# A change to a kernel

A Trainium2 kernel in raw Bass. Each change is traced through the code before it is run; then its result is given, and at the end why.

## The inputs

From the reference program:

~~~python
kernel_name = 'mk_early_fusion_d1_tok_img768_r4_15b259'
~~~

The reference program's inputs, by name, type and shape:

~~~text
x: float32 [32, 224, 224, 3]
txt: float32 [32, 77, 192]
L0_tok_W: float32 [192, 768]
L0_tok_b: float32 [192]
L0_tok_cls_token: float32 [1, 1, 192]
L0_tok_pos_embed: float32 [1, 197, 192]
L0_attn_Wq: float32 [192, 192]
L0_attn_bq: float32 [192]
L0_attn_Wk: float32 [192, 192]
L0_attn_bk: float32 [192]
L0_attn_Wv: float32 [192, 192]
L0_attn_bv: float32 [192]
L0_attn_Wo: float32 [192, 192]
L0_attn_bo: float32 [192]
L0_ffn_Wsc: float32 [192, 4]
L0_ffn_bsc: float32 [4]
L0_ffn_W1c: float32 [4, 192, 768]
L0_ffn_b1c: float32 [4, 768]
L0_ffn_W2c: float32 [4, 768, 192]
L0_ffn_b2c: float32 [4, 192]
L0_ffn_Wsu: float32 [192, 4]
L0_ffn_bsu: float32 [4]
L0_ffn_W1u: float32 [4, 192, 768]
L0_ffn_b1u: float32 [4, 768]
L0_ffn_W2u: float32 [4, 768, 192]
L0_ffn_b2u: float32 [4, 192]
~~~

## The kernel

This version passes the check below. Parts that the changes do not touch are left out, as marked.

~~~python
from contextlib import ExitStack
import numpy as np
import concourse.bass as bass
from concourse import mybir
F32 = mybir.dt.float32
BF16 = mybir.dt.bfloat16
F32R = mybir.dt.float32r
U32 = mybir.dt.uint32
ALU = mybir.AluOpType
ACT = mybir.ActivationFunctionType
AX = mybir.AxisListType
P = 128
B = 32
D = 192
NPATCH, NTXT = 196, 77
S = 1 + NPATCH + NTXT
# ... lines 17 to 19 left out
TXT1 = P - IMG1
TL = S - 2 * P
NG = B // 4
KC = 96
EC = 6
EPS = 1e-5
BIG = -1e30
SCALE = 0.25
NE = 8
FF = 768
NX = 4
N = B * S
CAP = N // NX
COLS = 2 * B + NG
FLAT = 3 * B
UNIT = 9
ROWS = 256
CT = (N + NX * (ROWS - 1)) // ROWS
UT = (N - CAP + NX * (ROWS - 1)) // ROWS
FIXED = -(-N // ROWS)
DEPTH = 4
TILES = -(-(CT + UT) // DEPTH) * DEPTH
RN = CT * ROWS
FC = FF // P
W1O, B1O, W2O, B2O = 0, 2 * FF, 2 * FF + FC, 2 * FF + FC + FC * D
WCOLS = B2O + D
DX = 2 * P
# ... lines 47 to 53 stand in the diff
CONSTS = dict(valid=COLS, ids=COLS, away=COLS, seg=NX * COLS, seg9=NX * UNIT, seg96=NX * FLAT, quarter=4, rank=NX, base=2 * NX,
              kth=KTH, tile=TILES, rows=TILES, lane=1, one=2 * NX)
CWIDTH = sum(CONSTS.values())
STEADY = [("PV1", 4), ("PV2", 4), ("E0", 0), ("X", 1), ("E1", 0), ("V0", 1), ("QK0", 1), ("UT0", 4), ("UT1", 4), ("QK1", 1),
          ("KQt0", "1"), ("KQt1", "1"), ("X2", 5), ("V1", 1), ("PV0", 3), ("XTt", "0"), ("ATt", "8"), ("RTt", "10"), ("UTt", "7"),
          ("AT", 4), ("RT", 5), ("RK", "12"), ("QKt", "0"), ("X2t", "9"), ("KQ0", 1), ("KQ1", 1), ("MT", 2), ("Vt", "0"), ("KQ2", 1), ("WO", 4),
# ... lines 60 to 74 stand in the diff
GEN, RND = ordinals(STEADY), ordinals(ROUNDS)
RORDER = list(RND)
class Turn:
# ... lines 78 to 83 stand in the diff
        self.consts = sb("route_consts", [P, CWIDTH])
        self.c, at = {}, 0
        for name, n in CONSTS.items():
            self.c[name] = self.consts[:, at:at + n]
            at += n
        self.before = sb("before", [P, P])
        self.ones = sb("ones", [P, P])
        self.ident = sb("ident", [P, P])
        self.by_token = sb("by_token", [P, COLS, NE])
        self.OH = sb("OH", [P, 2, NX, COLS])
        self.key = sb("key", [P, NX, COLS])
        self.pmax = sb("pmax", [P, COLS, 2])
        self.meta = sb("meta", [P, 2, COLS, 2])
        self.pos = sb("pos", [P, 2, COLS], U32)
        self.cnt = sb("cnt", [P, NX])
        self.counts = sb("counts", [P, 2 * NX])
        self.more = sb("more", [P, 2 * NX, KTH])
        self.nt = sb("nt", [P, 2 * NX])
        self.skip = sb("skip", [P, 2 * NX])
        self.first = sb("first", [P, 2 * NX])
        self.used = sb("used", [P, 2 * NX + 1])
        self.past = sb("past", [P, EARLY, NX - 1])
        self.tex = sb("tex", [P, EARLY])
        self.wrow = sb("wrow", [P, TILES], U32)
        self.lrow = sb("lrow", [P, TILES], U32)
        self.srow = sb("srow", [P, CT - FIXED], U32)
        self.stage = sb("stage", [P, 2, GROUP, RW])
        self.pad = sb("pad", [P, RW])
        self.padpos = sb("padpos", [P, 2, NX], U32)
class Handed:
    def __init__(self, sem):
        self.sorted_out = [sem(f"sorted_out{i}") for i in range(2)]
# ... lines 116 to 124 left out
def place_tiles(dve, K, done, ne, lo, hi, past, moved, tex, start):
# ... lines 126 to 135 left out
    if start:
        done(dve.scalar_tensor_tensor(tex, bc(K.used[:, 0:1], [P, m]), float(ROWS), tex, ALU.mult, ALU.add))
    done(dve.tensor_tensor(K.lrow[:, lo:hi], tex, C["rows"][:, at], ALU.add))
def send_ids(pool, K, list_d, kind, c, sent):
    pool.indirect_dma_start(list_d[:, :], bass.IndirectOffsetOnAxis(K.pos[:, kind, c:c + 1], 0), K.meta[:, kind, c, :],
                            None, bounds_check=ROWS + NX * RN - 1, oob_is_err=False).then_inc(sent, 16)
def send_pad(pool, K, sorted_d, half, e, sent):
    pool.indirect_dma_start(sorted_d[:, :], bass.IndirectOffsetOnAxis(K.padpos[:, half, e:e + 1], 0), K.pad[:],
                            None, bounds_check=NX * RN - 1, oob_is_err=False).then_inc(sent, 16)
def staged_by(n):
    return sum(16 * (GROUP if m % GROUP < GROUP - 1 else GROUP + 3) for m in range(n % 2, n + 1, 2))
def prepare(pool, K, H, n):
    half, cs = n % 2, slice(GROUP * n, GROUP * n + GROUP)
    if n >= 2:
        pool.wait_ge(H.sorted_out[half], 16 * GROUP * (n // 2))
    pool.wait_ge(H.pos_ready, n // GROUP + 1)
    pool.tensor_copy(K.stage[:, half, :, RC], K.meta[:, 0, cs, 0]).then_inc(H.ready, 1)
    pool.tensor_copy(K.stage[:, half, :, RC + 1], K.c["ids"][:, cs]).then_inc(H.ready, 1)
def send_staged(pool, K, H, sorted_d, n, k):
    half = n % 2
    pool.wait_ge(H.staged[half], staged_by(n))
    pool.wait_ge(H.ready, 2 * n + 2)
    send_row(pool, K, sorted_d, K.stage[:, half, k, :], GROUP * n + k, H.sorted_out[half])
def load_stage(sp, K, H, rows_d, n):
    u, part = divmod(n, GROUP)
    half = n % 2
    if n >= 2:
        sp.wait_ge(H.sorted_out[half], 16 * GROUP * (n // 2))
    for k in range(GROUP):
        at = GROUP * part + k
        if at < UNIT - 1:
            sp.dma_start(K.stage[:, half, k, 0:RC],
                         rows_d[4 * u + at // 2, at % 2 * P:(at % 2 + 1) * P, :]).then_inc(H.staged[half], 16)
        else:
            for q in range(4):
                sp.dma_start(K.stage[SLOT * q:SLOT * q + TL, half, k, 0:RC], rows_d[4 * u + q, 2 * P:S, :]).then_inc(H.staged[half], 16)
# ... lines 172 to 174 left out
def attention(nc, block, sem, H, A, K, rows_d, sorted_d, list_d, out):
    ctx = ExitStack()
    with ctx:
# ... lines 178 to 183 left out
        ident, by_token, C = K.ident, K.by_token, K.c
# ... lines 185 to 229 left out
        attt = sb("attt", [P, D])
        atttT = sb("atttT", [KC + 1, 2, P])
        xn2t = sb("xn2t", [P, DX])
        x2tT = sb("x2tT", [KC + 1, 2, P])
# ... lines 234 to 251 left out
        g_filled = sems("g_filled", 4)
        g_emptied = sems("g_emptied", 4)
        r_filled, r_emptied = sem("r_filled"), sem("r_emptied")
        capped_set, capped_read = sem("capped_set"), sem("capped_read")
        steps = sem("steps")
# ... lines 257 to 266 left out
        xn2_ready, xn2t_ready = sem("xn2_ready"), sem("xn2t_ready")
# ... lines 268 to 278 left out
        def bank(use, i):
            return GEN[use, i] % 4
        def nth(use, i):
            return GEN[use, i] // 4 + 1
# ... lines 283 to 288 left out
        def staging(t):
            u, part = divmod(t - 13, 4)
            return GROUP * u + part if 0 <= u < NG - 1 and part < GROUP else None
        @block.sync
        def _(sp):
# ... lines 294 to 300 left out
            for t in map(Turn, range(TURNS)):
                n = staging(t.t + 1)
                if n is not None:
                    if n < 2:
                        sp.wait_ge(stage_set, 1)
                    if n % GROUP == 0:
                        u = n // GROUP
# ... lines 308 to 311 left out
                if t.t == 0:
# ... lines 313 to 326 left out
                    sp.dma_start(list_d[0:ROWS, :].rearrange("(p t) c -> p (t c)", p=P), nobody[:, 0:4]).then_inc(padded, 16)
                    for e in range(NX):
                        sp.dma_start(list_d[ROWS + e * RN:ROWS + (e + 1) * RN, :].rearrange("(p t) c -> p (t c)", p=P),
# ... lines 330 to 333 left out
                elif t.t + 1 < B:
                    sp.wait_ge(g_emptied[bank("E1", t.t - 1)], nth("E1", t.t - 1))
# ... lines 336 to 341 left out
                if t.t % 4 == 1 and g < NG:
# ... lines 343 to 345 left out
                if t.tail[9] is not None:
# ... lines 347 to 349 left out
                    sp.wait_ge(g_emptied[bank("WOt", g)], nth("WOt", g))
# ... lines 351 to 353 left out
                if t.end is not None:
                    b = t.end
                    if b >= 2:
                        sp.wait_ge(rows_out[b % 2], stored(b - 2))
                    sp.wait_ge(g_emptied[bank("WO", b)], nth("WO", b))
# ... lines 359 to 362 left out
                if t.mid is not None:
                    b = t.mid
                    sp.wait_ge(g_emptied[bank("MT", b)], nth("MT", b))
# ... lines 366 to 371 left out
                if t.tail[9] is not None:
                    g = t.tail[9]
                    sp.wait_ge(xn2t_ready, g + 1)
                    for k in range(4):
                        sp.dma_start(rows_d[4 * g + k, 2 * P:S, 0:DX], xn2t[lanes(k), :]).then_inc(tails_out, 16)
            for p in range(2):
                sp.wait_ge(rows_out[p], 48 * (B // 2))
            sp.wait_ge(tails_out, 192 * NG)
            sp.wait_ge(padded, 16 * (1 + NX + 2))
            sp.wait_ge(pos_ready, NG + 2)
            sp.sem_inc(H.left, 1)
        @block.tensor
        def _(pe):
            pe.wait_ge(first_in, 16 * len(first))
            def fill(use, i):
                if nth(use, i) > 1:
                    pe.wait_ge(g_emptied[bank(use, i)], nth(use, i) - 1)
                return G[bank(use, i)]
            def filled(use, i, mm):
                mm.then_inc(g_filled[bank(use, i)], 1)
            def have(use, i):
                pe.wait_ge(g_emptied[bank(use, i)], nth(use, i))
# ... lines 394 to 408 left out
            def turn_tokens(use, i, src, tiles):
                g = fill(use, i)
                for c in range(2):
                    for k in range(tiles):
                        x = src[:, k, c * KC:(c + 1) * KC] if tiles > 1 else src[:, c * KC:(c + 1) * KC]
                        mm = pe.transpose(g[0:KC, (c * tiles + k) * P:(c * tiles + k + 1) * P], x, ident[:])
                filled(use, i, mm)
# ... lines 416 to 420 left out
            def project_out(b):
                have("AT", b)
                g = fill("WO", b)
# ... lines 424 to 427 left out
                filled("WO", b, mm)
            def route(use, i, xTs, tiles):
                g = fill(use, i)
                for k in range(tiles):
                    o = g[:, k * NE:(k + 1) * NE]
                    pe.matmul(o, xTs[:, 0, tok(k)], w_r[0:KC + 1, 0, :], start=True, stop=False)
                    mm = pe.matmul(o, xTs[0:KC, 1, tok(k)], w_r[0:KC, 1, :], start=False, stop=True)
                filled(use, i, mm)
# ... lines 436 to 470 left out
                    for i in range(GH):
                        rows = slice(SLOT * i, SLOT * (i + 1))
                        mm = pe.matmul(R[:, i, at:at + n], q[rows, JG + j, klo:klo + P], q[rows, j, qlo:qlo + n],
                                       start=True, stop=True, skip_group_check=True)
                mm.then_inc(r_filled, 1)
            def values(b, j):
                pt = PT[(JG * b + j) % 2]
                pe.wait_ge(masked, JG * b + j + 1)
                g = fill(f"PV{j}", b)
                for k, (lo, n, at) in enumerate(((0, S, 0), (P, S - P, S), (2 * P, TL, 2 * S - P))):
                    for i in range(GH):
                        v = V[b % 4][:, k, GH * j + i, :] if k < 2 else Vt[b // 4 % 2][b % 4][:, GH * j + i, :]
                        mm = pe.matmul(g[SLOT * i:SLOT * (i + 1), lo:S], v, pt[:, i, at:at + n], start=(k == 0), stop=(k == 2),
                                       tile_position=(0, SLOT * i), skip_group_check=True)
                filled(f"PV{j}", b, mm)
            def rank(u):
                pe.wait_ge(oh_ready, u + 1)
                g, n = fill("RK", u), NX * UNIT
                mine = K.OH[:, 0, :, u * UNIT:(u + 1) * UNIT]
                pe.matmul(g[:, 0:n], K.before[:], mine, start=True, stop=True)
                filled("RK", u, pe.matmul(g[:, n:2 * n], K.ones[:], mine, start=True, stop=True))
            def turn_values(use, i, src, cols):
                g = fill(use, i)
                for j in range(JG):
                    mm = pe.transpose(g[:, j * P:(j + 1) * P], src[:, j, cols], ident[:])
                filled(use, i, mm)
# ... lines 497 to 502 stand in the diff
                    maxs(t.mid, 0)
                if t.fin is not None:
                    values(t.fin, 1)
                    values(t.fin, 2)
                if t.new is not None:
                    embed(t.new, 0)
                if t.at is not None:
                    scores(t.at, 0)
                if t.pre is not None:
                    pe.wait_ge(xn_ready, t.pre + 1)
                    turn_tokens("X", t.pre, xn, 2)
                if t.new is not None:
                    embed(t.new, 1)
                if t.mid is not None:
                    maxs(t.mid, 1)
                if t.pre is not None:
                    have("X", t.pre)
                    project("V0", t.pre, xnT, w_qkv, 0, slice(2 * D, 3 * D))
                    project("QK0", t.pre, xnT, w_qkv, 0, slice(0, 2 * D))
                if t.at is not None:
                    scores(t.at, 1)
                if t.fin is not None:
                    for j in range(JG):
                        have(f"PV{j}", t.fin)
                    turn_values("UT0", t.fin, Usb[t.fin % 2], tok(0))
                    turn_values("UT1", t.fin, Usb[t.fin % 2], tok(1))
                if t.pre is not None:
                    project("QK1", t.pre, xnT, w_qkv, 1, slice(0, 2 * D))
                if t.tail[1] is not None:
                    g = t.tail[1]
                    pe.wait_ge(rrt_ready, g + 1)
                    turn_heads("KQt0", g, rrt, 1, range(0, 4))
                    turn_heads("KQt1", g, rrt, 1, range(4, 6))
                if t.mid is not None:
                    maxs(t.mid, 2)
# ... lines 538 to 543 stand in the diff
                    have("V0", t.at)
                    have("V1", t.at)
                    have("Vt", t.at // 4)
                    values(t.at, 0)
                if t.tail[0] is not None:
                    if t.t == 0:
                        pe.wait_ge(consts_in, 16 * len(loads))
# ... lines 551 to 560 stand in the diff
                    pe.wait_ge(usbt_copied, 4 * t.tail[7] + 4)
                    turn_values("UTt", t.tail[7], UsbT, slice(0, P))
                if t.mid is not None:
                    maxs_tail(t.mid)
                if t.fin is not None:
                    have("UT0", t.fin)
                    have("UT1", t.fin)
                    turn_tokens("AT", t.fin, att, 2)
# ... lines 569 to 580 stand in the diff
                    pe.wait_ge(rr_ready, 2 * t.pre + 2)
                    turn_heads("KQ0", t.pre, rr, 2, (0, 1))
                    turn_heads("KQ1", t.pre, rr, 2, (2, 3))
                if t.mid is not None:
                    pe.wait_ge(nmax_ready, t.mid + 1)
                    g = fill("MT", t.mid)
                    filled("MT", t.mid, pe.transpose(g[:, 0:P], nm[:], ident[:]))
                if t.at is not None:
                    scores(t.at, 2)
                if t.tail[0] is not None:
                    project("Vt", t.tail[0], xntT, w_qkv, 0, slice(2 * D, 3 * D))
                if t.pre is not None:
                    turn_heads("KQ2", t.pre, rr, 2, (4, 5))
                if t.fin is not None:
                    project_out(t.fin)
                if t.tail[8] is not None:
                    have("ATt", t.tail[8])
                    project("WOt", t.tail[8], atttT, w_o, 0, slice(0, D))
        @block.scalar
        def _(act):
            act = nc.scalar
            act.wait_ge(consts_set, n_set)
            def take(use, i):
                act.wait_ge(g_filled[bank(use, i)], nth(use, i))
                return G[bank(use, i)]
            def emptied(use, i, ins):
                ins.then_inc(g_emptied[bank(use, i)], 1)
            def copy_tokens(use, i, dst, tiles):
                g = take(use, i)
                emptied(use, i, act.activation(dst[0:KC, :, :], g[0:KC, 0:2 * tiles * P].rearrange("p (c t) -> p c t", c=2), ACT.Copy))
# ... lines 611 to 623 left out
            for t in map(Turn, range(TURNS)):
# ... lines 625 to 628 left out
                    act.wait_ge(z_ready, t.tail[11] + 1)
                    act.activation(ez[:], z[:], ACT.Exp).then_inc(e_ready, 1)
                if t.at is not None:
                    weights(t.at, 0)
                if t.pre is not None:
                    copy_tokens("X", t.pre, xnT, 2)
                if t.pre is not None:
                    copy_values("V0", t.pre, 0)
                if t.at is not None:
                    weights(t.at, 1)
                if t.tail[1] is not None:
                    g = t.tail[1]
                    if g:
                        act.wait_ge(tails_copied, 4 * g)
                    for use, lo, n in (("KQt0", 0, 4), ("KQt1", 4, 2)):
                        src = take(use, g)
                        emptied(use, g, act.activation(QKTt[:, lo:lo + n, :], src[:, 0:n * P].rearrange("p (j t) -> p j t", t=P), ACT.Copy))
                if t.end is not None:
                    if t.end:
                        act.wait_ge(g_filled[bank("RT", t.end - 1)], nth("RT", t.end - 1))
                    copy_tokens("X2", t.end, x2T, 2)
                if t.pre is not None:
                    copy_values("V1", t.pre, 1)
                if t.at is not None:
                    if t.at >= 2:
                        act.wait_ge(g_filled[bank("UT1", t.at - 2)], nth("UT1", t.at - 2))
                        act.wait_ge(usbt_copied, t.at - 1)
# ... lines 656 to 662 stand in the diff
                if t.fin is not None:
# ... lines 664 to 669 stand in the diff
                    copy_tokens("X2t", t.tail[9], x2tT, 1)
                if t.pre is not None:
                    copy_heads(t.pre, 0)
                    copy_heads(t.pre, 1)
                if t.mid is not None:
                    if t.mid:
                        act.wait_ge(mrow_in[(t.mid - 1) % 2], 112 * ((t.mid - 1) // 2 + 1))
                    g = take("MT", t.mid)
                    emptied("MT", t.mid, act.activation(mT[:], g[:, 0:P], ACT.Copy))
                if t.at is not None:
                    weights(t.at, 2)
                if t.tail[0] is not None:
                    g = t.tail[0]
                    src = take("Vt", g)
                    for k in range(4):
                        ins = act.activation(Vt[g % 2][k][lanes(k), :, 0:HD],
                                             src[lanes(k), 0:D].rearrange("p (h d) -> p h d", d=HD), ACT.Copy)
                    emptied("Vt", g, ins)
                if t.pre is not None:
                    copy_heads(t.pre, 2)
        @block.gpsimd
        def _(pool):
            for x in (rr, rrt, nm, *ht, *QKT):
                pool.memset(x[:], 0.0).then_inc(zeroed, 1)
            pool.memset(stage[:], 0.0).then_inc(stage_set, 1)
            pool.memset(K.pad[:, 0:RC + 1], 0.0).then_inc(pad_set, 1)
# ... lines 696 to 716 left out
            def rope_add(b, k):
                pool.wait_ge(g_emptied[bank(f"QK{k}", b)], nth(f"QK{k}", b))
                if b and k == 0:
                    pool.wait_ge(g_filled[bank("KQ2", b - 1)], nth("KQ2", b - 1))
# ... lines 721 to 726 left out
            for t in map(Turn, range(TURNS)):
                if t.fin is not None:
                    b = t.fin
                    pool.wait_ge(g_emptied[bank("PV0", b)], nth("PV0", b))
                    pool.wait_ge(g_emptied[bank("PV1", b)], nth("PV1", b))
                    pool.wait_ge(g_emptied[bank("PV2", b)], nth("PV2", b))
                    if b % 4 == 0 and b:
                        pool.wait_ge(g_filled[bank("UTt", b // 4 - 1)], nth("UTt", b // 4 - 1))
                    pool.tensor_copy(UsbT[:, :, lanes(b)], Usb[b % 2][:, :, 2 * P:S]).then_inc(usbt_copied, 1)
                if t.end is not None:
                    root(LN2, t.end, 2)
# ... lines 738 to 752 left out
                if t.pre is not None:
                    rope_add(t.pre, 1)
                    b = t.pre
                    if t.tail[1] is not None:
                        pool.wait_ge(g_emptied[bank("KQt0", t.tail[1])], nth("KQt0", t.tail[1]))
                        pool.wait_ge(g_emptied[bank("KQt1", t.tail[1])], nth("KQt1", t.tail[1]))
                    pool.tensor_copy(QKT[b % 3][:, :, 2 * P:S], QKTt[:, :, lanes(b)]).then_inc(tails_copied, 1)
                if t.tail[0] is not None:
                    g = t.tail[0]
                    pool.wait_ge(g_emptied[bank("QKt", g)], nth("QKt", g))
                    if g:
                        pool.wait_ge(g_filled[bank("KQt1", g - 1)], nth("KQt1", g - 1))
# ... lines 765 to 773 left out
                if t.t % 4 == 3 and (t.t + 1) // 4 < NG:
                    root(LN1T, (t.t + 1) // 4, 1)
        @block.vector
        def _(dve):
# ... lines 778 to 782 left out
            for x in (xnT, attT, x2T, xntT, atttT, x2tT):
# ... lines 784 to 804 left out
            def take(use, i):
                dve.wait_ge(g_filled[bank(use, i)], nth(use, i))
                return G[bank(use, i)]
            def emptied(use, i, ins):
                ins.then_inc(g_emptied[bank(use, i)], 1)
            def reduce_max(b, j):
                dve.wait_ge(r_filled, RND[f"M{j}", b] + 1)
                if j == 0 and b:
                    dve.wait_ge(g_filled[bank("MT", b - 1)], nth("MT", b - 1))
# ... lines 814 to 838 left out
            def scale_tail(g):
                if g:
                    dve.wait_ge(g_filled[bank("XTt", g - 1)], nth("XTt", g - 1))
# ... lines 842 to 860 left out
            order = bc(C["rank"].rearrange("p (a b e) -> p a b e", a=1, b=1), [P, UNIT, 2, NX])
# ... lines 862 to 884 left out
            def position(u):
                pmax, mine, n = K.pmax[:, cols(u), :], K.OH[:, 0, :, cols(u)], NX * UNIT
                over_c = lambda x: bc(x.rearrange("p (e a) -> p e a", a=1), per_unit)
                dve.wait_ge(oh_ready, u + 1)
                dve.tensor_tensor(K.key[:, :, cols(u)], mine, bc(pmax[:, :, 0].rearrange("p (a c) -> p a c", a=1), per_unit), ALU.mult)
                then(dve.reciprocal(mx[:], pmax))
                dve.tensor_tensor(K.meta[:, :, cols(u), 0].rearrange("p s c -> p c s"), pmax, mx[:], ALU.mult)
                g = take("RK", u)
                then(dve.tensor_tensor_scan(flat(run_[:]), C["seg9"], g[:, n:2 * n], 0.0, ALU.mult, ALU.add))
                then(dve.tensor_tensor(flat(rk[:]), flat(run_[:]), g[:, n:2 * n], ALU.subtract))
                emptied("RK", u, dve.tensor_tensor(flat(rk[:]), flat(rk[:]), g[:, 0:n], ALU.add))
                dve.wait_ge(g_emptied[bank("RK", u)], nth("RK", u))
                then(dve.tensor_tensor(rk[:], rk[:], over_c(K.cnt[:]), ALU.add))
                then(dve.tensor_tensor(rk[:], rk[:], mine, ALU.mult))
                then(dve.tensor_tensor(K.cnt[:], K.cnt[:], run_[:, :, UNIT - 1], ALU.add))
                then(dve.tensor_reduce(posf[:], rk[:].rearrange("p e c -> p c e"), AX.X, ALU.add))
                dve.tensor_tensor(K.pos[:, 0, cols(u)], posf[:], C["away"][:, cols(u)], ALU.add).then_inc(pos_ready, 1)
            def pads():
                for half in range(2):
                    dve.tensor_scalar(K.padpos[:, half, :], K.cnt[:], float(half * P), C["lane"], ALU.add, ALU.add).then_inc(pos_ready, 1)
            def early_tiles():
                then(dve.tensor_tensor(K.counts[:, 0:NX], K.cnt[:], C["base"][:, 0:NX], ALU.subtract))
                then(dve.tensor_scalar(K.counts[:, 0:NX], K.counts[:, 0:NX], float(1 - ROWS), None, ALU.add))
                count_tiles(dve, K, then, NX)
                dve.tensor_scalar(K.skip[:, 0:NX], K.nt[:, 0:NX], -float(ROWS), float(RN), ALU.mult, ALU.add)
                dve.memset(K.used[:], 0.0)
                then(dve.tensor_tensor_scan(K.first[:, 0:NX], C["one"][:, 0:NX], K.nt[:, 0:NX], 0.0, ALU.mult, ALU.add))
                place_tiles(dve, K, then, NX, 0, EARLY, K.past[:], K.past[:], K.tex[:], 0)
                then(dve.tensor_scalar(K.first[:, 0:NX], K.first[:, 0:NX], float(EARLY), None, ALU.min))
                dve.tensor_copy(K.used[:, 0:1], K.first[:, 0:1])
                then(dve.tensor_tensor(K.used[:, 1:NX], K.first[:, 1:NX], K.first[:, 0:NX - 1], ALU.subtract))
            for t in map(Turn, range(TURNS)):
# ... lines 917 to 924 left out
                if t.end is not None:
                    b = t.end
                    g = take("WO", b)
                    x = h[b % 8][:].rearrange("p t d -> p (t d)")
                    emptied("WO", b, dve.tensor_tensor(x, g[:, 0:2 * D], x, ALU.add))
                if t.tail[9] is not None:
                    g = take("WOt", t.tail[9])
                    x = ht[t.tail[9] % 4]
                    emptied("WOt", t.tail[9], dve.tensor_tensor(x[:], g[:, 0:D], x[:], ALU.add))
                if t.mid is not None:
                    reduce_max(t.mid, 0)
                if t.end is not None:
                    b = t.end
                    dve.wait_ge(g_emptied[bank("WO", b)], nth("WO", b))
                    stats(LN2, 0, h[b % 8][:, 0, :])
                    aggr(LN2, 2, stats(LN2, 1, h[b % 8][:, 1, :]))
                if t.tail[9] is not None:
                    g = t.tail[9]
                    dve.wait_ge(g_emptied[bank("WOt", g)], nth("WOt", g))
# ... lines 944 to 952 left out
                if t.end is not None:
                    b = t.end
                    if b >= 2:
                        dve.wait_ge(rows_out[b % 2], stored(b - 2))
                        dve.wait_ge(g_filled[bank("X2", b - 2)], nth("X2", b - 2))
# ... lines 958 to 960 left out
                if t.new is not None:
# ... lines 962 to 964 left out
                    dve.wait_ge(g_emptied[bank("E0", b)], nth("E0", b))
                    stats(LN1, 0, h[b % 8][:, 0, :])
                    dve.wait_ge(txt_in[b % 4], 16 * (b // 4 + 1))
                    dve.wait_ge(g_emptied[bank("E1", b)], nth("E1", b))
# ... lines 969 to 975 left out
                if t.new is not None:
                    b = t.new
                    if t.pre is not None:
                        dve.wait_ge(g_filled[bank("X", t.pre)], nth("X", t.pre))
                    dve.wait_ge(rstd_ready[LN1], b + 1)
                    scale(LN1, 0, xn[:, 0, :], h[b % 8][:, 0, :])
                    scale(LN1, 1, xn[:, 1, :], h[b % 8][:, 1, :]).then_inc(xn_ready, 1)
                if t.fin is not None:
                    b = t.fin
                    if b:
                        dve.wait_ge(g_filled[bank("AT", b - 1)], nth("AT", b - 1))
                    for k in range(2):
                        divide(f"UT{k}", b, k, att[:, k, :])
                if t.pre is not None:
                    if t.pre:
                        dve.wait_ge(rr_ready, 2 * t.pre)
                    rotate("QK1", t.pre, 1, ropeA[:, 1, :], ropeB[:, 1, :])
                if t.mid is not None:
                    reduce_max(t.mid, 2)
                if t.tail[9] is not None:
                    g = t.tail[9]
                    if g:
                        dve.wait_ge(tails_out, 192 * g)
                        dve.wait_ge(g_filled[bank("X2t", g - 1)], nth("X2t", g - 1))
                    dve.wait_ge(rstd_ready[LN2T], g + 1)
                    scale_twice(LN2T, 0, xn2t[:], ht[g % 4][:]).then_inc(xn2t_ready, 1)
                if t.mid is not None:
                    b = t.mid
                    dve.wait_ge(r_filled, RND["T", b] + 1)
                    rows = slice(0, JG * SLOT)
                    dve.tensor_reduce(nm[rows, 36:40], R[rows, :, 0:S], AX.X, ALU.max, negate=True).then_inc(r_emptied, 1)
                    x = nm[:, 0:36].rearrange("p (h r) -> p h r", r=3)
# ... lines 1008 to 1013 stand in the diff
                if t.tail[7] is not None:
                    if t.tail[7]:
                        dve.wait_ge(g_filled[bank("ATt", t.tail[7] - 1)], nth("ATt", t.tail[7] - 1))
                    divide("UTt", t.tail[7], 2, attt[:])
                if t.end is not None:
                    g = take("RT", t.end)
                    c = UNIT * (t.end // 4) + 2 * (t.end % 4)
# ... lines 1021 to 1034 stand in the diff
                    if g:
                        dve.wait_ge(rrt_ready, g)
                    rotate("QKt", g, 2, ropeAt[:], ropeBt[:])
                g = (t.t + 1) // 4
                if t.t % 4 == 3 and g < NG:
                    aggr(LN1T, 1, norm_tail(g))
                    scale_tail(g)
class Tile:
    def __init__(self, quad, i):
        self.quad, self.i, self.n, self.par = quad, i, quad * DEPTH + i, i % 2
        self.number = self.n if isinstance(quad, int) else None
        self.opens = self.number is None or self.number == 0
        self.closes = self.number is None or self.number == STATIC - 1
    def before(self, k):
        return Tile(self.quad, self.i - k) if self.i >= k else Tile(self.quad - 1, self.i - k + DEPTH)
    def next(self):
        return Tile(self.quad + (self.i + 1) // DEPTH, (self.i + 1) % DEPTH)
    def at_least(self, n):
        return self.number is None or self.number >= n
    def sorted(self):
        return self.number is not None and self.number < FIXED
    def both(self):
        return self.number is not None and FIXED <= self.number < CT
    def gathers(self):
        return (self.quad - len(range(self.i, FIXED, DEPTH))) * 32 + 32
    def lists(self):
        return (self.quad - len(range(self.i, FIXED, DEPTH))) * 16 + 16
# ... lines 1062 to 1065 left out
UNITS = GROUP * (NG - 1)
# ... lines 1067 to 1088 left out
def experts(nc, block, sem, H, A, K, rows_d, sorted_d, list_d, out):
    ctx = ExitStack()
    with ctx:
# ... lines 1092 to 1109 left out
        mine96 = sb("mine96", [P, NX, NG, 4])
# ... lines 1111 to 1115 left out
        past = sb("late_past", [P, TILES - EARLY, 2 * NX - 1])
        moved = sb("late_moved", [P, TILES - EARLY, 2 * NX - 1])
        tex = sb("late_tex", [P, TILES - EARLY])
# ... lines 1119 to 1129 left out
        X = [sb(f"X{i}", [P, 2, RW]) for i in range(DEPTH)]
        late = [sb(f"late_X{i}", [P, 2, RW]) for i in range(DEPTH)]
        base = [sb(f"base_rows{i}", [P, 2, D]) for i in range(DEPTH)]
        XH = [sb(f"XH{i}", [P, 2 * ROWS], F32R) for i in range(2)]
        XL = [sb(f"XL{i}", [P, ROWS], F32R) for i in range(2)]
        Wh = [sb(f"Wh{i}", [P, 2 * FF], F32R) for i in range(2)]
        Wl = [sb(f"Wl{i}", [P, 2 * FF], F32R) for i in range(2)]
        Gl = [sb(f"Gl{i}", [P, FC, ROWS]) for i in range(2)]
# ... lines 1138 to 1148 left out
        sorted_out, spread_out, merged = H.sorted_out, sem("spread_out"), sem("merged")
# ... lines 1150 to 1157 left out
        h_filled, g_ready = sem("h_filled"), sem("g_ready")
        y_filled, yb_ready, y_ready = sem("y_filled"), sem("yb_ready"), sem("y_ready")
        y_out = sems("y_out")
        apart = {e: sem(f"apart_{i}") for i, e in enumerate((nc.sync.engine, nc.gpsimd.engine))}
        def wait_apart(eng, semaphore, value):
            eng.wait_ge(semaphore, value)
            if not isinstance(value, int):
                eng.sem_inc(apart[eng.engine], 1)
        out_rows = out.rearrange("b s d -> (b s) d")
        all_rows = rows_d.rearrange("b s d -> (b s) d")
        def load_last(eng):
            if eng is not nc.vector:
                eng.wait_ge(placed, 1)
            return eng.value_load(last_quad[0:1, 0:1], min_val=STATIC // DEPTH - 1, max_val=TILES // DEPTH - 1)
        def rows(t):
            return late[t.i] if t.at_least(FIXED) else X[t.i]
        def halves(w, half):
            return w[:, 0:2 * FF].rearrange("p (c h f) -> p c h f", c=2, h=2)[:, :, half, :]
        @block.sync
        def _(sp):
            def load_w(t):
                row = sp.value_load(wrow[0:1, bass.ds(t.n, 1)], min_val=0, max_val=(2 * NX - 1) * P)
                sp.dma_start(W[t.i][:, 0:W2O], A["experts"][bass.ds(row, P), 0:W2O]).then_inc(w_in[t.i], 16)
                if t.sorted():
                    load_sorted(t)
                sp.dma_start(W[t.i][:, W2O:WCOLS], A["experts"][bass.ds(row, P), W2O:WCOLS]).then_inc(w2_in[t.i], 16)
# ... lines 1184 to 1190 stand in the diff
                sp.dma_start(X[t.i][:], sorted_d[bass.ds(row, ROWS), :].rearrange("(p k) c -> p k c", k=2)).then_inc(sorted_in[t.i], 16)
            def load_both(n):
                row = sp.value_load(K.srow[0:1, n:n + 1], min_val=0, max_val=NX * RN)
                sp.dma_start(late[(FIXED + n) % DEPTH][:], sorted_d[bass.ds(row, ROWS), :].rearrange("(p k) c -> p k c", k=2)).then_inc(both_in[n], 16)
            def load_list(t):
                if t.at_least(FIXED + DEPTH):
                    wait_apart(sp, list_in[t.i], t.lists() - 16)
                row = sp.value_load(lrow[0:1, bass.ds(t.n, 1)], min_val=0, max_val=NX * RN)
                sp.dma_start(L[:, bass.ds(t.n * 4, 4)], list_d[bass.ds(row, ROWS), :].rearrange("(p k) c -> p (k c)", k=2)).then_inc(list_in[t.i], 16)
            def body(t):
                if t.number == 0:
                    for i in range(DEPTH):
                        load_w(Tile(0, i))
                    for n in (UNITS, UNITS + 1):
                        load_stage(sp, K, H, rows_d, n)
                if t.number == 1:
                    load_stage(sp, K, H, rows_d, UNITS + 2)
                if t.at_least(DEPTH):
                    if t.number == EARLY:
                        sp.wait_ge(placed, 1)
                        for half in range(2):
                            sp.wait_ge(sorted_out[half], 16 * GROUP * len(range(half, GROUP * NG, 2)))
                        sp.wait_ge(H.pads_out, 16 * 2 * NX)
                    if t.number is None:
                        load_list(t)
                    if t.at_least(FIXED + DEPTH):
# ... lines 1217 to 1224 left out
                    if EARLY + 2 <= t.n < EARLY + 2 + CT - FIXED if t.number is not None else False:
                        load_both(t.number - EARLY - 2)
            tiles(sp, body, load_last, lambda t: None)
        @block.gpsimd
        def _(pool):
            for n in (UNITS, UNITS + 1):
                prepare(pool, K, H, n)
            for k in range(GROUP):
# ... lines 1233 to 1249 left out
            def gather(t):
# ... lines 1251 to 1255 left out
                for k in range(2):
                    pool.indirect_dma_start(late[t.i][:, k, 0:RC], None, all_rows, bass.IndirectOffsetOnAxis(gids(t)[:, k:k + 1], 0),
                                            bounds_check=N - 1, oob_is_err=False).then_inc(x_in[t.i], 16)
# ... lines 1259 to 1272 left out
            def fetch(t):
# ... lines 1274 to 1287 left out
                for k in range(2):
                    pool.indirect_dma_start(base[t.i][:, k, :], None, out_rows, bass.IndirectOffsetOnAxis(target(t)[:, k:k + 1], 0),
                                            bounds_check=N - 1, oob_is_err=False).then_inc(base_in[t.i], 16)
            def send(t):
# ... lines 1292 to 1294 left out
                for k in range(2):
                    pool.indirect_dma_start(out_rows, bass.IndirectOffsetOnAxis(target(t)[:, k:k + 1], 0), Y[t.i][:, k, :],
                                            None, bounds_check=N - 1, oob_is_err=False).then_inc(y_out[t.i], 16)
            def body(t):
                if t.number == 1:
                    for k in range(GROUP):
# ... lines 1301 to 1303 left out
                if t.number == 3:
                    for k in range(GROUP):
                        send_staged(pool, K, H, sorted_d, UNITS + 2, k)
                if t.number is not None and DEPTH <= t.number < DEPTH + NX:
                    if t.number == DEPTH:
                        pool.wait_ge(H.pos_ready, NG + 2)
                    for half in range(2):
                        send_pad(pool, K, sorted_d, half, t.number - DEPTH, H.pads_out)
# ... lines 1312 to 1360 left out
        def _(pe):
            def turn(t):
# ... lines 1363 to 1369 left out
                for k in range(2):
                    pe.transpose(xt_ps[:, k * P:(k + 1) * P], x[:, k, 0:P], eye[:])
                    mm = pe.transpose(xt_ps[:, ROWS + k * P:ROWS + (k + 1) * P],
                                      x[:, k, P:DX], eye[:])
                mm.then_inc(xt_filled, 1)
            def up(t):
                for f in range(FC):
# ... lines 1377 to 1383 left out
                    xa, xl, xb = XH[t.par][:, 0:ROWS], XL[t.par][:], XH[t.par][:, ROWS:2 * ROWS]
                    products = ((Wh, a, xa), (Wh, a, xl), (Wl, a, xa), (Wh, b, xb), (Wl, b, xb))
                    for k, (w, cols, x) in enumerate(products):
                        mm = pe.matmul(h_ps[f % 3][:, 0:ROWS], w[t.par][:, cols], x, start=(k == 0), stop=(k == len(products) - 1))
# ... lines 1388 to 1435 left out
        def _(act):
# ... lines 1437 to 1439 left out
            def split(t, half):
# ... lines 1441 to 1443 left out
                act.activation(halves(Wh[t.par], half), halves(W[t.i], half), ACT.Copy).then_inc(wh_ready, 1)
# ... lines 1445 to 1449 left out
            def body(t):
# ... lines 1451 to 1456 left out
                for f in range(FC):
                    act.wait_ge(h_filled, t.n * FC + f + 1)
                    act.activation(Gl[t.par][:, f, :], h_ps[f % 3][:, 0:ROWS], ACT.Gelu,
# ... lines 1460 to 1467 left out
        def _(dve):
# ... lines 1469 to 1479 left out
            def table(ne, lo, hi):
                count_tiles(dve, K, done, ne)
                done(dve.tensor_tensor(K.skip[:, 0:ne], K.nt[:, 0:ne], K.used[:, 1:ne + 1], ALU.subtract))
                dve.tensor_scalar(K.skip[:, 0:ne], K.skip[:, 0:ne], -float(ROWS), float(RN), ALU.mult, ALU.add)
                done(dve.tensor_tensor(K.nt[:, 0:ne], K.nt[:, 0:ne], K.used[:, 0:ne], ALU.subtract))
                done(dve.tensor_tensor_scan(first[:, 0:ne], C["one"][:, 0:ne], K.nt[:, 0:ne], 0.0, ALU.mult, ALU.add))
                at = slice(lo - EARLY, hi - EARLY)
                place_tiles(dve, K, done, ne, lo, hi, past[:, at, 0:ne - 1], moved[:, at, 0:ne - 1], tex[:, at], EARLY)
# ... lines 1488 to 1499 left out
            tail = lambda x: bc(whole(x)[:, :, 8:9], [P, NX * NG, 4])
            quarter = bc(C["quarter"].rearrange("p (a q) -> p a q", a=1), [P, NX * NG, 4])
            def turned(t):
                dve.wait_ge(xh_ready, t.n + 1)
                dve.tensor_tensor(XL[t.par][:], xt_ps[:, 0:ROWS], XH[t.par][:, 0:ROWS], ALU.subtract)
                low, cols = slice(D - P, P), slice(ROWS, 2 * ROWS)
                dve.tensor_tensor(XH[t.par][low, cols], xt_ps[low, cols], XH[t.par][low, cols], ALU.subtract).then_inc(xt_ready, 1)
            def split(t, half):
                dve.wait_ge(wh_ready, t.n * 2 + (half + 1))
                if t.at_least(2):
                    dve.wait_ge(h_filled, (t.n - 1) * FC)
                dve.tensor_tensor(halves(Wl[t.par], half), halves(W[t.i], half), halves(Wh[t.par], half),
# ... lines 1512 to 1518 left out
            def add_rest(t):
# ... lines 1520 to 1525 left out
                for k in range(2):
                    rest = base[t.i][:, k, :] if t.based() else x[:, k, DX:RC]
                    by = x[:, k, RC:RC + 1] if t.sorted() or t.both() else L[:, bass.ds(t.n * 4 + 2 * k, 1)]
                    ins = dve.scalar_tensor_tensor(Y[t.i][:, k, :], Yb[t.i][:, k, :], by, rest, ALU.mult, ALU.add)
# ... lines 1530 to 1584 left out
            def unique_tiles():
                done(dve.tensor_tensor(counts[:, 0:NX], K.cnt[:], C["base"][:, 0:NX], ALU.subtract))
                done(dve.tensor_copy(counts[:, NX:2 * NX], run_[:, :, COLS - 1]))
                table(2 * NX, EARLY, TILES)
                done(dve.tensor_tensor(rowf[:], tex[:, FIXED - EARLY:TILES - EARLY], C["rows"][:, FIXED - EARLY:TILES - EARLY], ALU.add))
                done(dve.tensor_scalar(lrow[:, FIXED:TILES], rowf[:], float(ROWS - NX * RN), 0.0, ALU.add, ALU.max))
                done(dve.tensor_scalar(K.srow[:], rowf[:, 0:CT - FIXED], float(NX * RN), None, ALU.min))
                done(dve.tensor_tensor(turns_f[:], C["tile"][0:1, FIXED - EARLY:CT + 1 - EARLY],
# ... lines 1593 to 1595 left out
                done(dve.tensor_scalar(first[0:1, 2 * NX - 1:2 * NX], first[0:1, 2 * NX - 1:2 * NX], float(EARLY), None, ALU.add))
# ... lines 1597 to 1643 left out
def build(nc, A, out):
    ctx = ExitStack()
    with ctx:
        K = Routed(lambda name, shape, dt=F32: ctx.enter_context(nc.sbuf_tensor(name, shape, dt)))
        sem = lambda name: ctx.enter_context(nc.semaphore(name))
        H = Handed(sem)
        rows_d = nc.dram_tensor("rows_d", [B, S, RC], F32).ap()
        sorted_d = nc.dram_tensor("sorted_d", [NX * RN + ROWS, RW], F32).ap()
        list_d = nc.dram_tensor("list_d", [ROWS + NX * RN, 2], F32).ap()
# ... lines 1653 to 1657 left out
def layout(I):
# ... lines 1659 to 1690 left out
    tail = at == UNIT - 1
    valid = ~tail | (lane % SLOT < TL)
    ids = np.where(tail, (4 * u + lane // SLOT) * S + 2 * P + lane % SLOT, (4 * u + at // 2) * S + at % 2 * P + lane)
    c = dict(valid=valid, ids=np.where(valid, ids, 0), away=np.where(valid, 0.0, AWAY), seg=np.tile(col > 0, (P, NX)),
             seg9=np.tile(np.arange(UNIT) > 0, (P, NX)), seg96=np.tile(np.arange(FLAT) > 0, (P, NX)),
             quarter=lane // SLOT == np.arange(4)[None, :], rank=np.tile(NX - np.arange(NX), (P, 1)),
             base=np.tile(np.concatenate([RN * np.arange(NX), ROWS + RN * np.arange(NX)]), (P, 1)), kth=np.tile(ROWS * np.arange(KTH), (P, 1)),
             tile=np.tile(np.arange(TILES), (P, 1)), rows=np.tile(ROWS * np.arange(TILES), (P, 1)), lane=lane, one=np.ones((P, 2 * NX)))
# ... lines 1699 to 1722 left out
~~~

## The check

Each version is built for the chip and then run in the instruction-level simulator with its race detector on. The run must end, and the outputs must be finite and agree with the reference within bounds. A version can fail by a data race, a semaphore race, a deadlock, NaN or inf, wrong values, a read of memory that it has not written, or a refusal by the build. The simulator fills memory that was never written with NaN and refuses most reads of bytes that still belong to an earlier tile. The race detector takes semaphore waits and drains, with what follows from them, as order. Queue order serves between TensorE's matmuls and transposes, except in the row-tile case below; on another engine it does not order a compute instruction's write after an earlier compute instruction's read, whatever the distance. It also counts as data races, when nothing orders them, two engines on one PSUM bank and 32-partition quadrant, reads included; two matmuls from different row tiles of one tiling mode into one bank and quadrant; and two Pool instructions in which different Q7 cores both read or both write the same 16 partitions, the cores being counted from each operand's start partition. A wait on an engine's compute instruction covers its earlier compute instructions. Most reads of SBUF or PSUM bytes last written under another tensor's name are refused, padding included.

## Change 1, to the kernel above

~~~diff
--- before.py
+++ after.py
@@ -47,7 +47,7 @@
 RC = DX + D
 RW = RC + 2
 GROUP = 3
-EARLY = -(-(N - N // NG - NX * (ROWS - 1)) // ROWS)
+EARLY = -(-(N - 2 * (N // NG) - NX * (ROWS - 1)) // ROWS)
 NOWHERE = 2.0 ** 14
 AWAY = 2.0 ** 17
 KTH = CT
@@ -60,15 +60,21 @@
           ("WOt", "8")]
 ROUNDS = [("M0", 2), ("S0", 3), ("M1", 2), ("S1", 3), ("M2", 2), ("T", 2), ("S2", 3)]
 TURNS = 4 * (NG - 1) + 12 + 1
+LAST = 4 * (NG - 1)
+HURRIED = {"8": LAST + 7, "9": LAST + 8, "10": LAST + 8, "11": LAST + 9, "12": LAST + 9}
+FINAL = {LAST + 7: [use for use in STEADY if use[0] not in ("ATt", "WO", "WOt")] + [("ATt", "8"), ("WO", 4), ("WOt", "8")],
+         LAST + 8: [("RK", "12"), ("X2", 5), ("X2t", "9"), ("RT", 5), ("RTt", "10")]}
 def item(lag, t):
     if isinstance(lag, str):
+        if HURRIED.get(lag) == t:
+            return NG - 1
         g, rest = divmod(t - int(lag), 4)
-        return g if rest == 0 and 0 <= g < NG else None
+        return g if rest == 0 and 0 <= g < NG - (lag in HURRIED) else None
     return t - lag if 0 <= t - lag < B else None
 def ordinals(uses):
     table = {}
     for t in range(TURNS):
-        for use, lag in uses:
+        for use, lag in FINAL.get(t, uses) if uses is STEADY else uses:
             if item(lag, t) is not None:
                 table[use, item(lag, t)] = len(table)
     return table
@@ -78,6 +84,7 @@
     def __init__(self, t):
         self.t = t
         self.new, self.pre, self.mid, self.at, self.fin, self.end = (item(k, t) for k in range(6))
+        self.hurried = t >= LAST + 7
         self.tail = {k: item(str(k), t) for k in (0, 1, 7, 8, 9, 10, 11, 12)}
 class Routed:
     def __init__(self, sb):
@@ -497,6 +504,8 @@
             for t in map(Turn, range(TURNS)):
                 if t.t == 2:
                     pe.wait_ge(later_in, 16 * len(later))
+                if t.hurried and t.tail[12] is not None:
+                    rank(t.tail[12])
                 if t.mid is not None:
                     for c in range(3):
                         have(f"KQ{c}", t.mid)
@@ -538,6 +547,9 @@
                 if t.end is not None:
                     pe.wait_ge(xn2_ready, t.end + 1)
                     turn_tokens("X2", t.end, xn2[t.end % 2], 2)
+                if t.hurried and t.tail[9] is not None:
+                    pe.wait_ge(xn2t_ready, t.tail[9] + 1)
+                    turn_tokens("X2t", t.tail[9], xn2t, 1)
                 if t.pre is not None:
                     project("V1", t.pre, xnT, w_qkv, 1, slice(2 * D, 3 * D))
                 if t.at is not None:
@@ -551,10 +563,10 @@
                         pe.wait_ge(consts_set, n_set)
                     pe.wait_ge(xnt_ready, t.tail[0] + 1)
                     turn_tokens("XTt", t.tail[0], xnt, 1)
-                if t.tail[8] is not None:
+                if t.tail[8] is not None and not t.hurried:
                     have("UTt", t.tail[8])
                     turn_tokens("ATt", t.tail[8], attt, 1)
-                if t.tail[10] is not None:
+                if t.tail[10] is not None and not t.hurried:
                     have("X2t", t.tail[10])
                     route("RTt", t.tail[10], x2tT, 1)
                 if t.tail[7] is not None:
@@ -569,12 +581,18 @@
                 if t.end is not None:
                     have("X2", t.end)
                     route("RT", t.end, x2T, 2)
-                if t.tail[12] is not None:
+                if t.hurried and t.tail[8] is not None:
+                    have("UTt", t.tail[8])
+                    turn_tokens("ATt", t.tail[8], attt, 1)
+                if t.hurried and t.tail[10] is not None:
+                    have("X2t", t.tail[10])
+                    route("RTt", t.tail[10], x2tT, 1)
+                if t.tail[12] is not None and not t.hurried:
                     rank(t.tail[12])
                 if t.tail[0] is not None:
                     have("XTt", t.tail[0])
                     project("QKt", t.tail[0], xntT, w_qkv, 0, slice(0, 2 * D))
-                if t.tail[9] is not None:
+                if t.tail[9] is not None and not t.hurried:
                     pe.wait_ge(xn2t_ready, t.tail[9] + 1)
                     turn_tokens("X2t", t.tail[9], xn2t, 1)
                 if t.pre is not None:
@@ -656,7 +674,7 @@
                     attended(t.at, 0)
                 if t.tail[0] is not None:
                     copy_tokens("XTt", t.tail[0], xntT, 1)
-                if t.tail[8] is not None:
+                if t.tail[8] is not None and not t.hurried:
                     if t.tail[8]:
                         act.wait_ge(g_filled[bank("WOt", t.tail[8] - 1)], nth("WOt", t.tail[8] - 1))
                     copy_tokens("ATt", t.tail[8], atttT, 1)
@@ -664,6 +682,9 @@
                     if t.fin:
                         act.wait_ge(g_filled[bank("WO", t.fin - 1)], nth("WO", t.fin - 1))
                     copy_tokens("AT", t.fin, attT, 2)
+                if t.hurried and t.tail[8] is not None:
+                    act.wait_ge(g_filled[bank("WOt", t.tail[8] - 1)], nth("WOt", t.tail[8] - 1))
+                    copy_tokens("ATt", t.tail[8], atttT, 1)
                 if t.tail[9] is not None:
                     if t.tail[9]:
                         act.wait_ge(g_filled[bank("RTt", t.tail[9] - 1)], nth("RTt", t.tail[9] - 1))
@@ -1008,6 +1029,8 @@
                     dve.wait_ge(r_emptied, 4 * b + 3)
                     dve.wait_ge(capped_read, JG * b + JG)
                     dve.tensor_tensor(x[:, :, 2], x[:, :, 1], x[:, :, 2], ALU.min).then_inc(nmax_ready, 1)
+                if t.hurried and t.tail[12] == NG - 2:
+                    position(t.tail[12])
                 if t.tail[10] is not None:
                     g = take("RTt", t.tail[10])
                     emptied("RTt", t.tail[10], dve.tensor_copy(by_token[:, UNIT * t.tail[10] + UNIT - 1, :], g[:, 0:NE]))
@@ -1021,14 +1044,16 @@
                     emptied("RT", t.end, dve.tensor_copy(by_token[:, c:c + 2, :].rearrange("p c e -> p (c e)"), g[:, 0:2 * NE]))
                 if t.tail[10] is not None:
                     dve.wait_ge(g_emptied[bank("RTt", t.tail[10])], nth("RTt", t.tail[10]))
+                    if t.hurried:
+                        dve.wait_ge(g_emptied[bank("RT", t.end)], nth("RT", t.end))
                     soften(t.tail[10])
                 if t.tail[11] is not None:
                     choose(t.tail[11])
-                if t.tail[12] is not None:
+                if t.tail[12] is not None and not (t.hurried and t.tail[12] == NG - 2):
                     position(t.tail[12])
                 if t.tail[12] == NG - 1:
                     pads()
-                if t.t == 4 * (NG - 2) + 13:
+                if t.t == 4 * (NG - 3) + 13:
                     early_tiles()
                 if t.tail[0] is not None:
                     g = t.tail[0]
@@ -1184,7 +1209,7 @@
             def load_sorted(t):
                 if t.number == 0:
                     for half in range(2):
-                        sp.wait_ge(sorted_out[half], 16 * GROUP * len(range(half, GROUP * (NG - 1), 2)))
+                        sp.wait_ge(sorted_out[half], 16 * GROUP * len(range(half, GROUP * (NG - 2), 2)))
                 if t.number >= DEPTH:
                     sp.wait_ge(sid_ready, t.n - (DEPTH - 1))
                 row = sp.value_load(lrow[0:1, bass.ds(t.n, 1)], min_val=0, max_val=NX * RN - ROWS)
~~~

### Trace

1. Hunks in order.
 - `EARLY` formula.
 - `LAST`, `HURRIED`, `FINAL`; `item` and `ordinals` alter the G bank order.
 - `Turn.hurried`.
 - PE: `rank` moves to turn start, `X2t` after `X2`, `ATt` and `RTt` after `RT`.
 - ACT: the `ATt` copy moves after `AT`.
 - DVE: `position(NG-2)` moves forward; an extra `RT` wait stands before `soften`; `early_tiles` moves to another turn.
 - SP: tile 0 waits for fewer `sorted_out` increments.

2. Constants. N = 8768 and N//NG = 1096. Old EARLY is ceil(6652/256) = 26; the new one is ceil(5556/256) = 22. FIXED = 35, CT = 38, UT = 29, TILES = 68. Does six groups' data guarantee 22 full tiles? They hold 6576 tokens. Each of four experts loses at most 255, so at least ceil(5556/256) = 22 full tiles exist. `early_tiles` subtracts `ROWS - 1` before counting, which is that floor. The bound holds.

3. Turns. LAST = 28.
 - Lag 8 of group 7 falls on 35, lags 9 and 10 on 36, lags 11 and 12 on 37.
 - The plain branch gives only g < 7 for those lags, so turns 36, 37, 38, 39 and 40 do not repeat group 7.
 - Group 6 keeps lag 11 at 35 and lag 12 at 36.
 - Lag 7 of group 7 stays at 35; `fin` = 31 is at 35 and `end` = 31 at 36.
 - No lag returns two groups in one turn.

4. Does PE order equal `FINAL[35]`? Live uses in the code: PV1, PV2, UT0, UT1, X2(30), UTt(7), AT(31), RT(30), ATt(7), WO(31), WOt(7). The filtered STEADY list has the same order, with ATt, WO, WOt appended. With four banks, ATt takes X2's bank, WO takes UTt's and WOt takes AT's. ACT empties X2 and AT; DVE empties UTt before it takes RT. The order agrees.

5. Turn 36 on PE: `rank(6)`, X2(31), X2t(7), RT(31), RTt(7), the same as `FINAL[36]`. RK reuses RT(30)'s bank, emptied by DVE in 35. X2, X2t and RT reuse those of ATt, WO and WOt, the last two emptied at the head of DVE's turn 36. RTt reuses RK(6)'s bank. Could DVE wait for RTt before it empties RK? `position(t.tail[12])` stands before `g = take("RTt", ...)`, so RK is released first. That closes the cycle.

6. DVE takes RTt before RT in turn 36, while PE fills RT first. They lie in different banks, and RTt's fill does not need RT emptied. RTt needs `have("X2t", 7)`, an ACT copy after X2, whose waits on RT(30) and RTt(6) are old. `xn2_ready` and `xn2t_ready` are raised earlier in DVE's turn. No cycle.

7. Turn 35 on ACT: AT waits for WO(30); then ATt waits for WOt(6), filled in 31 or 32 at latest by the old schedule. The dropped `if t.tail[8]` guard is safe because g = 7. `atttT` is thus free. `attt` is written by `divide("UTt", 7, ...)` after ATt(6) is filled, and PE has `have("UTt", 7)` before its transpose. `UsbT` keeps its count of 32 copies.

8. Does `soften(7)` read every `by_token` column? RT(31) is copied in the same turn, above it, and the new `dve.wait_ge(g_emptied[bank("RT", t.end)], ...)` covers that write; RTt has its own wait. The Trainium skill says the DVE's drain does not make a same-engine read-after-write safe, so this wait is needed, and it is present. `t.end` is 31 here, never None.

9. `position(6)` now precedes `soften(7)` in one turn. Its last unfenced instruction reads `posf` and writes `K.pos`. `mx` and `rk` reads are followed by `then` steps, and a completion wait covers earlier instructions. `posf` is written again only in `position(7)`, after many such steps. At turn 37 ACT's Exp waits for `z_ready` 8; `choose(7)` then raises `oh_ready` 8, PE's `rank(7)` runs, and `position(7)` and `pads()` follow. `ez` was last read by `choose(6)`, earlier on DVE than the `z_ready` step. RK(7) reuses X2(31)'s bank, emptied in turn 36. The chain terminates.

10. `early_tiles` runs at 4·5+13 = 33. `position(5)` ran at 32 and `position(6)` comes at 36, so `cnt` holds exactly groups 0 to 5. `K.past` and `K.tex` have 22 rows and `place_tiles` is called with 0 to EARLY. Late `K.cnt` changes follow fenced reads.

11. Tile 0's wait: `range(half, 18, 2)` has 9 entries, so 16·3·9 = 432 for either half. Could unit 18's increments meet 432 while unit 16 is missing? `prepare(18)` waits for 48·9 = 432 first, and `prepare(19)` does the same for half 1. Units 0 to 17 are thus all landed. Rows of groups 6 and 7 get positions at or above the six-group counts, so they miss the full tiles 0 to 21.

12. Stage order: SP's iteration 36 begins unit 18 at its top, before that iteration sends group 7's `tails_out`. A wait for 192·7 therefore cannot be met by group 7's increments. DVE's own wait for 192·7 precedes the `xn2t_ready` that releases them.

13. Experts: at tile 22 SP waits for `placed`, for all 12 units of each half (576), and for `pads_out` of 128. Pads go out at tiles 4 to 7 and unit 23 at tile 3. `load_both` shifts from tiles 28–30 to 24–26, after `placed`; `late` is used by `rows` only from tile 35. The `FIXED - EARLY` slices start at 13 within 46. The turn at which DVE reaches `unique_tiles` is left out, so whether it depends on EARLY is not shown; no printed line puts it after tile 22. Late tables grow by 4·15·4 = 240 bytes, early ones shrink by 64.

14. Weighing: the printed waits close every bank reuse, and data needed by the earlier tiles is ordered by 432. The riskiest new access is `soften(7)` reading columns that RT(31) wrote in the same turn, closed by the added `g_emptied` wait. The residual doubt is the unseen place of `unique_tiles`. The forecast is a pass.

Verdict before the run: it passes the check (chance of passing: 80 in 100).

### Result

The version passed the check. It also gave the right result on a Trainium2 chip.

## Why change 1 passed

A near version failed with a data race:

~~~text
RaceCondition: Single-core race (core 0)
READ(by_token) without proper synchronization with prior op WRITE(by_token) which is DVE instruction #1507, but this READ is only synchronized with DVE instructions through #1506.
Prior Instruction I-14151 : DVE TensorCopy wait:S[g_filled1]>=182 out=[dt.float32@by_token_set+552:[[576, 128], [1, 16]]] in=[dt.float32@gen1_set:[[512, 128], [1, 16]]]  update:S[g_emptied1]++1
Current Instruction I-14153 : DVE TensorReduce wait:S[g_emptied2]>=182 out=[dt.float32@mx_set:[[18, 128], [1, 18]]] in=[dt.float32@by_token_set+504:[[576, 128], [4, 18], [1, 4]]] op=AluOpType.max axis=AxisListType.X  update:S[steps]++1
~~~

From that version to this one:

~~~diff
--- before.py
+++ after.py
@@ -1045,4 +1045,6 @@
                 if t.tail[10] is not None:
                     dve.wait_ge(g_emptied[bank("RTt", t.tail[10])], nth("RTt", t.tail[10]))
+                    if t.hurried:
+                        dve.wait_ge(g_emptied[bank("RT", t.end)], nth("RT", t.end))
                     soften(t.tail[10])
                 if t.tail[11] is not None:
~~~

The easiest place to break was `soften(7)`. In the kernel before the change, group 7's `RTt` used lag 10 and fell in turn 38, while `RT(31)` was copied in turn 36. The wait on `RTt`'s `g_emptied` therefore covered the earlier `RT` copy, since a wait on an engine's compute instruction covers its earlier compute instructions.

`HURRIED` puts both in turn 36, where DVE issues the `RTt` copy before the `RT` copy. The old wait then covers everything up to `RTt` and not `RT(31)`. The added `dve.wait_ge(g_emptied[bank("RT", t.end)], nth("RT", t.end))` fences that last copy.

The near version lacks only this wait and its `if t.hurried:` guard. Its message names the `RT` copy at offset 552: column 63 + 6 = 69, times 8. The `TensorReduce` reads from 504 (column 63), and waits only for `g_emptied2` at 182, which is the `RTt` wait; `RT` increments `g_emptied1`. The deciding rule is the checker's: only waits and drains order a read after a write on DVE. The Trainium skill's VectorE page agrees that the pipeline drain does not make such a read safe on trn2.

The trace in hindsight. The forecast was right. Step 8 decided it, naming the columns that `RT(31)` wrote in the same turn and the added wait; the near version's message confirms that pair. Step 6 had already noted that DVE takes `RTt` before `RT`, which is why the `RTt` wait alone is too weak.

The last sentence of step 12 says too much: `xn2t_ready` releases only the four printed stores of `xn2t`, 64 of the 192 `tails_out` counts per group, and the lines that raise the rest are left out.

The recount gives the same 22 early tiles, 432 and 576 for `sorted_out`, 128 for `pads_out`, and the same bank reuses. Step 9's `choose` and `ez` chain, step 12's 192·7 wait on SP and step 13's place of `unique_tiles` rested on left-out lines. The pass settles the doubt about `unique_tiles` for the simulated run, and the chip run also gave the right result.

To carry over. When a schedule change brings two producers on DVE into one turn, check which is issued last and whether the consumer's wait names that one; a wait on the earlier producer does not cover the later.
